# A change to a kernel

A Trainium2 kernel in raw Bass. Each change is traced through the code before it is run; then its result is given, and at the end why.

## The inputs

From the reference program:

~~~python
kernel_name = 'mk_seq_preln_d1_jaxref_r8_7d34bc'
_drawn_inputs = setup_inputs
def setup_inputs(seed: int=0):
    np.random.seed(seed)
    _w = jnp.asarray
    def _L0_attn_setup():
        import jax, jax.numpy as jnp
        import numpy as np
        key = jax.random.key(seed)
        k1, k2, k3 = jax.random.split(key, 3)
        N, S, D = (8, 256, 128)
        x = jax.random.normal(k1, (N, S, D), dtype=jnp.float32)
        std = np.sqrt(2.0 / D).astype(np.float32)
        w_lhs = jax.random.normal(k2, (1, 1, D), dtype=jnp.float32) * std
        w_rhs = jax.random.normal(k3, (1, 1, D), dtype=jnp.float32) * std
        return {'x': x, 'w_lhs': w_lhs, 'w_rhs': w_rhs}
    _L0_attn_in = _L0_attn_setup()
    def _L0_ffn_setup():
        import math
        import jax, jax.numpy as jnp
        import numpy as np
        TOP_K = 2
        _GELU_C = math.sqrt(2.0 / math.pi)
        def gelu_new(x):
            return 0.5 * x * (1.0 + jnp.tanh(_GELU_C * (x + 0.044715 * x * x * x)))
        key = jax.random.key(seed)
        ks = jax.random.split(key, 6)
        B, T, C, E, H = (2, 256, 128, 8, 512)
        s_in = 1.0 / math.sqrt(C)
        s_hid = 1.0 / math.sqrt(H)
        return {'x': jax.random.normal(ks[0], (B, T, C), dtype=jnp.float32), 'router_w': jax.random.normal(ks[1], (E, C), dtype=jnp.float32) * s_in, 'w_fc': jax.random.normal(ks[2], (E, C, H), dtype=jnp.float32) * s_in, 'b_fc': jax.random.normal(ks[3], (E, H), dtype=jnp.float32) * 0.02, 'w_proj': jax.random.normal(ks[4], (E, H, C), dtype=jnp.float32) * s_hid, 'b_proj': jax.random.normal(ks[5], (E, C), dtype=jnp.float32) * 0.02}
    _L0_ffn_in = _L0_ffn_setup()
    _d = {'L0_attn_x': _L0_attn_in['x'], 'L0_attn_w_lhs': _L0_attn_in['w_lhs'], 'L0_attn_w_rhs': _L0_attn_in['w_rhs'], 'L0_ffn_router_w': _L0_ffn_in['router_w'], 'L0_ffn_w_fc': _L0_ffn_in['w_fc'], 'L0_ffn_b_fc': _L0_ffn_in['b_fc'], 'L0_ffn_w_proj': _L0_ffn_in['w_proj'], 'L0_ffn_b_proj': _L0_ffn_in['b_proj']}
    _x0 = _d['L0_attn_x']
    _d['L0_attn_x'] = jax.random.normal(jax.random.fold_in(jax.random.key(seed), 1), (4, 1024, 128), dtype=_x0.dtype)
    del _x0
    return _d
def setup_inputs(seed=0):
    import zlib
    import numpy as np
    out = dict(_drawn_inputs(seed))
    spreads = {}
    factors = {'L0_ffn_b_fc': 6.116, 'L0_ffn_b_proj': 4.093}
    for name, (base, spread) in spreads.items():
        noise = np.random.default_rng([zlib.crc32(name.encode()), seed]).standard_normal(out[name].shape)
        drawn = base * np.exp(spread * noise) if base else spread * noise
        out[name] = jnp.asarray(drawn.astype(out[name].dtype))
    for name, factor in factors.items():
        out[name] = (out[name] * factor).astype(out[name].dtype)
    return out
~~~

## The kernel

This version passes the check below. Parts that the changes do not touch are left out, as marked.

~~~python
import math
from contextlib import ExitStack
import concourse.bass as bass
from concourse import mybir
P = 128
F32 = mybir.dt.float32
F32R = mybir.dt.float32r
F16 = mybir.dt.float16
U32 = mybir.dt.uint32
I32 = mybir.dt.int32
ALU = mybir.AluOpType
ACT = mybir.ActivationFunctionType
# ... lines 13 to 17 left out
def preln_attention_moe(nc, x, w_lhs, w_rhs, router_wT, w_fc, b_fc, w_proj, b_proj, out):
    NT = x.shape[1]
    D = x.shape[2]
    E = router_wT.shape[1]
    HID = w_fc.shape[2]
    HC = HID // P
    B = 4
    BT = NT // B
    S = BT * P
    N = NT * P
    K = 2
    ROW = D + 4
    NUMBER, FIRST_EXPERT, GATES = D, D + 1, D + 2
    H = 2
    W = H * P
    NB = 8
    FULL = 3 * NB
    NTILES = FULL + (K * N + E * (P - 1)) // P - H * FULL
    TURNS = -(-NTILES // NB)
    NTABLE = TURNS * NB
    for n in (2, 3, 4):
        assert (K * n * S - E * (W - 1)) // W >= (n - 1) * NB
    GROUPS = [slice(0, NB), slice(NB, 2 * NB), slice(2 * NB, FULL), slice(FULL, NTABLE)]
    ORDER = list(range(FULL - 4))
# ... lines 42 to 46 left out
    assert sorted(ORDER) == list(range(NTILES))
    NH = 4
    NR = 2 * NB
# ... lines 50 to 53 left out
    with ExitStack() as ctx:
# ... lines 55 to 58 left out
        TU = BT // 2
# ... lines 60 to 64 left out
        ROUNDS = [(b * BT + half * TU, b * BT + half * TU + TU) if b == B - 2 else (b * BT, (b + 1) * BT)
                  for b in range(B) for half in range(2 if b == B - 2 else 1)]
        ROUNDS_BY = [sum(stop <= (b + 1) * BT for _, stop in ROUNDS) for b in range(B)]
# ... lines 68 to 109 left out
        slots_in = sb("slots_in", [P, NB * H * ROW], F32)
# ... lines 111 to 138 left out
        before = sb("before", [P, P], F16)
# ... lines 140 to 158 left out
        digit = sb("digit", [P, NB], F32)
        digits = sb("digits", [P, TURNS, NB], F32)
        turn_number = sb("turn_number", [P, TURNS], F32)
        turn_experts = sb("turn_experts", [P, TURNS], I32)
# ... lines 163 to 168 left out
        xs_all = slots_in[:, :].rearrange("p (a h r) -> p a h r", a=NB, h=H)
        xs = [xs_all[:, a, :, :] for a in range(NB)]
# ... lines 171 to 176 left out
        row_gate = sb("row_gate", [P, NB, H], F32)
        gate_parts = sb("gate_parts", [P, NB, K, H], F32)
        chosen_row = sb("chosen_row", [P, NB, H], F32)
        bank = [ctx.enter_context(nc.psum_tensor(f"bank{i}", [P, 512], F32)) for i in range(2)]
# ... lines 181 to 199 left out
        wpr_in = sem("wpr_in")
# ... lines 201 to 231 left out
        again_shifted = sem("again_shifted")
# ... lines 233 to 254 left out
        ranks_kept = sem("ranks_kept")
# ... lines 256 to 267 left out
        table_made = sem("table_made")
        xs_in = [sem(f"xs_in{a}") for a in range(NB)]
        xT_made = sem("xT_made")
        first_turned = sem("first_turned")
        stepped = sem("stepped")
# ... lines 273 to 289 left out
        EXPS = 2 * BT
# ... lines 291 to 321 left out
        def exp_at(b, n):
            return EXPS * b + n + 1
# ... lines 324 to 332 left out
        def make_table(eng, link, settle, group):
            of = GROUPS[group]
            last_group = group + 1 == len(GROUPS)
# ... lines 336 to 354 left out
            if group == 0:
# ... lines 356 to 375 left out
            if not last_group:
                settle()
                link(eng.tensor_scalar(capped[:, :, :], per_expert[:, 1:3, :], float(NB), None, ALU.min))
                yield
            settle()
            if group:
# ... lines 382 to 416 left out
            turns = slice(of.start // NB, of.stop // NB)
            link(eng.tensor_tensor(digits[:, turns, :], e_.rearrange("p (i a) -> p i a", a=NB),
                                   digit[:, :].unsqueeze(1).to_broadcast([P, n // NB, NB]), ALU.mult))
            yield
            settle()
            link(eng.tensor_reduce(turn_number[:, turns], digits[:, turns, :], AX_X, ALU.add))
            yield
            settle()
            link(eng.tensor_copy(turn_experts[:, turns], turn_number[:, turns]))
            yield
            settle()
            if group == 0:
                link(eng.tensor_tensor(used[:, :], capped[:, 1, :], capped[:, 0, :], ALU.subtract))
                yield
                settle()
            elif not last_group:
                link(eng.tensor_tensor(used[:, :], used[:, :], capped[:, 1, :], ALU.add))
                yield
                settle()
                link(eng.tensor_tensor(used[:, :], used[:, :], capped[:, 0, :], ALU.subtract))
                yield
                settle()
            eng.scalar_tensor_tensor(out=tile_start[:, of], in0=e_, scalar=float(N), in1=last, op0=ALU.mult, op1=ALU.add).then_inc(table_made, 1)
        def halves_of(k):
            return H if ORDER[k] < FULL else 1
        def returned_by(k):
            return 16 * sum(halves_of(j) for j in range(k % NR, k, NR))
        def run_each_tile(load_experts, step, lag, between):
            opened = set()
            for k in range(NTILES):
                turn = ORDER[k] // NB
                if turn not in opened:
                    if 0 < turn < len(GROUPS):
                        between(turn)
                    load_experts(turn)
                    opened.add(turn)
                step(k, k % NB)
            for k in range(NTILES, NTILES + lag):
                step(k, k % NB)
        DIGIT = E.bit_length() - 1
        def no_experts(turn):
# ... lines 458 to 464 stand in the diff
            return (digits[turn] >> (DIGIT * place)) & (E - 1)
        def up_ps(k, c):
            return sc_ps[:, 2 * (k % 2) + c // 2, (c % 2) * W:(c % 2) * W + halves_of(k) * P]
        def tile_there(k):
            return 0 <= k < NTILES
        def up_at(k):
            return k + 1
        def turned_at(k):
            return max(k - 1, 1)
        LATE = NTILES - 5
        def down_done(k):
            return (late_down, k - LATE + 1) if k >= LATE else (stepped, k + 4)
        @block.sync
        def _(sp):
            sp.dma_start(res[:, 0:TU, :], x[:, 0:TU, :]).then_inc(x0_in, 16)
            sp.dma_start(res[:, TU:BT, :], x[:, TU:BT, :]).then_inc(x_in[0], 16)
            sp.dma_start(w_d[:, 0:1], w_lhs).then_inc(w_in, 16)
            sp.dma_start(w_d[:, 1:2], w_rhs).then_inc(w_in, 16)
            sp.dma_start(rwT[:, :], router_wT).then_inc(rw_in, 16)
            for b in range(1, B):
                sp.dma_start(res[:, b * BT:(b + 1) * BT, :], x[:, b * BT:(b + 1) * BT, :]).then_inc(x_in[b], 16)
            sp.dma_start(bfc[:, :, :], b_fc).then_inc(small_in, 16)
            sp.dma_start(bpr[:, :, :], b_proj.unsqueeze(0).to_broadcast([P, E, D])).then_inc(small_in, 16)
            sp.dma_start(raw_fc[:, :], w_fc.rearrange("c e h -> c (e h)")).then_inc(wfc_in, 16)
            sp.dma_start(raw_proj[:, :], w_proj.rearrange("p e c d -> p (e c d)")).then_inc(wpr_in, 16)
            sp.wait_ge(emptied, 32)
            for a in range(2):
                sp.wait_ge(dispatched[a], 16 * K * BT)
            sp.wait_ge(table_made, 1)
            def more_dispatched(group):
                if group < 3:
                    sp.wait_ge(dispatched[group - 1], 16 * K * 2 * BT)
                sp.wait_ge(table_made, group + 1)
            def load(k, a):
                rows = halves_of(k) * P
                start = sp.value_load(tile_start[0:1, ORDER[k]:ORDER[k] + 1], min_val=0, max_val=E * N - rows)
                if k >= NB:
                    if k < NB + 3:
                        sp.wait_ge(stepped, turned_at(k - NB))
                    sp.wait_ge(row_made, k - NB + 2)
                sp.dma_start(xs[a][:, 0:halves_of(k), :],
                             slots[bass.ds(start, rows), :].rearrange("(p h) r -> p h r", h=halves_of(k))).then_inc(xs_in[a], 16)
            run_each_tile(no_experts, load, 0, more_dispatched)
            for a in range(NR):
                sp.wait_ge(returned[a], 16 * sum(halves_of(k) for k in range(a, NTILES, NR)))
            both = results[0:K * N, :].rearrange("(p t k) d -> p t (k d)", p=P, k=K)
            for u in range(2 * B):
# ... lines 512 to 518 left out
        def _(pool):
# ... lines 520 to 538 left out
            for a in range(NB):
# ... lines 540 to 602 left out
            def dispatch(b, i):
                t, k = divmod(i, K)
                n = b * BT + t
                pool.wait_ge(h2lo_made, n // TU + 1)
                pool.wait_ge(meta_made, next(r for r, (_, stop) in enumerate(ROUNDS) if n < stop) + 1)
                if n == 0:
                    pool.wait_ge(emptied, 32)
                pool.indirect_dma_start(out=slots[:, :], out_offset=bass.IndirectOffsetOnAxis(ap=slot[:, n, k:k + 1], axis=0),
                                        in_=stage[:, b % 2, t, :], in_offset=None).then_inc(dispatched[b % 2], 16)
# ... lines 612 to 622 left out
            def dispatch_own(b, part):
                for i, n in enumerate(PACE_OWN):
                    if (i >= 2) != part:
                        continue
                    pool.wait_ge(exp_made, exp_at(b + 1, n))
                    dispatch(b, i)
            def dispatch_max(b):
                for i, n in enumerate(PACE_MAX):
                    pool.wait_ge(max_made, maxed_at(b + 2, n))
                    dispatch(b, len(PACE_OWN) + i)
            def dispatch_next(b, part):
                for i, n in enumerate(PACE_NEXT):
                    if i // 4 == part:
                        pool.wait_ge(exp_made, exp_at(b + 2, n))
                        dispatch(b, len(PACE_OWN) + len(PACE_MAX) + i)
            for u in range(4):
                scale(u)
            for b in range(B):
                if b == 1:
                    low_part(2)
                if b == 2:
                    dispatch_max(b - 2)
                    dispatch_next(b - 2, 0)
                if b == B - 1:
                    dispatch_max(b - 2)
                    gate_powers(ROUNDS_BY[b - 1] - 2)
                    dispatch_next(b - 2, 0)
                if b >= 1:
                    scale_ln2(2 * b - 1)
                if b >= 2:
                    dispatch_next(b - 2, 1)
                if b >= 1:
                    gate_powers(ROUNDS_BY[b - 1] - 1)
                if b == 1:
                    beside_sums(2 * b)
                    for i in range(3, EMPTY_PIECES):
                        low_part(i)
# ... lines 660 to 669 stand in the diff
                    pool.partition_all_reduce(peaks[:, :], peak[:, :], P, RMAX).then_inc(peaks_made, 1)
                if b + 2 < B:
                    scale(2 * b + 4)
                    scale(2 * b + 5)
                if b == 0:
                    low_part(0)
# ... lines 676 to 686 stand in the diff
                dispatch(B - 2, i)
            scale_ln2(2 * B - 1)
            for i in range(11, 15):
                dispatch(B - 2, i)
            gate_powers(len(ROUNDS) - 1)
            for i in range(15, SCATTERS):
                dispatch(B - 2, i)
            LAST_SCATTERS = {6: range(0, 8), 7: range(8, SCATTERS)}
            def give_back(k, a):
                pool.wait_ge(row_made, k + 1)
                pool.wait_ge(gated_made, k + 1)
                for h in range(halves_of(k)):
                    pool.indirect_dma_start(out=results[:, :], out_offset=bass.IndirectOffsetOnAxis(ap=result_row[a][:, h:h + 1], axis=0),
                                            in_=gated[a][h], in_offset=None).then_inc(returned[a], 16)
            def step(k, a):
                for i in LAST_SCATTERS.get(k, ()):
                    dispatch(B - 1, i)
                if k >= 4:
                    if k < NTILES - 6:
                        pool.wait_ge(stepped, up_at(k))
                    give_back(k - 4, (k - 4) % NR)
            run_each_tile(no_experts, step, 4, lambda group: None)
        @block.scalar
        def _(act):
            def normalise(u, t):
                act.wait_ge(shift_made, u + 1)
                b = u // 2
                if b >= 2:
                    act.wait_ge(av_done, attended_at(EXPS * (b - 1) - 1))
                act.activation(h_aug[:, b % 2, (u % 2) * TU + t, 0:D], res[:, token_tile(u, t), :], ACT.Identity,
                               bias=shift[:, u % 2, t:t + 1], scale=rstd[:, u % 2, t:t + 1]).then_inc(h_made, 1)
            def high_parts(u):
                act.wait_ge(h_turned, u + 1)
                b = u // 2
                cols = slice((u % 2) * HALF, (u % 2 + 1) * HALF)
                src = bank[u % 2 if u < 2 else 0][:, :]
# ... lines 723 to 730 left out
            def exponent(b, n):
                m = EXPS * b + n
                if n < SHIFTS:
                    act.wait_ge(shifted, shifted_at(b, n))
                else:
                    act.wait_ge(again_shifted, TU * b + n - SHIFTS + 1)
# ... lines 737 to 755 left out
            def split_weights(i):
                raw, hi, lo = piece(i)
                if i == 0:
                    act.wait_ge(scales_made, 1)
                act.activation(hi, raw, ACT.Copy, scale=scale_up[:, 0:1])
                act.activation(raw, raw, ACT.Copy, scale=scale_up[:, 0:1]).then_inc(w_scaled, 1)
            act.wait_ge(rw_in, 16)
            act.activation(rw_hi, rwT[:, :], ACT.Copy).then_inc(rwhi_made, 1)
            for t in range(TU):
                normalise(0, t)
            act.wait_ge(w_made, 1)
            for u in range(2):
                high_parts(u)
            for b in range(B):
                if b == 1:
                    split_weights(0)
                    split_weights(1)
                keep_again(b, 0)
                if b == 1:
                    split_weights(2)
                keep_again(b, 1)
                if b >= 1:
                    make_h2(2 * b - 2, 0)
                    make_h2(2 * b - 2, 1)
                keep_again(b, 2)
                if b >= 1:
                    make_h2(2 * b - 2, 2)
                keep_again(b, 3)
                if b >= 1:
                    make_h2(2 * b - 2, 3)
                keep_rows(2 * b)
                for n in range(BT):
                    exponent(b, n)
                    if n == 0 and b >= 1:
                        high_h2(2 * b - 2)
                    if n in (1, 2, 3, 4) and b + 1 < B:
                        u, t = divmod(2 * (n - 1), TU)
                        normalise(2 * b + 2 + u, t)
# ... lines 794 to 801 stand in the diff
                        if n == BT - 1:
# ... lines 803 to 809 stand in the diff
                    exponent(b, n)
            act.wait_ge(small_in, 32)
            digits = {}
            def copy_xT(k, a):
                if k < 2:
                    act.wait_ge(first_turned, k + 1)
                else:
                    act.wait_ge(stepped, turned_at(k))
                n = 2 * halves_of(k) * P
                act.activation(xT[:, a % NH, 0:n], bank[a % 2][:, :].bitcast(F16)[:, 0:n], ACT.Copy).then_inc(xT_made, 1)
            def gelu(k, a):
                e = expert_of(digits, k)
                act.wait_ge(stepped, up_at(k))
                if k >= NH:
                    act.wait_ge(*down_done(k - NH))
                for c in range(HC):
                    ins = act.activation(hid[:, a % NH, c, 0:halves_of(k) * P], up_ps(k, c), ACT.Gelu_apprx_tanh,
                                         bias=bfc[:, e, c:c + 1], scale=scale_down[:, 0:1])
                ins.then_inc(gelu_done, 1)
            def step(k, a):
                if tile_there(k + 2):
                    copy_xT(k + 2, (a + 2) % NB)
                if tile_there(k):
                    gelu(k, a)
                if k < 2:
                    make_h2(2 * B - 2, 2 + k)
                    if k == 1:
                        high_h2(2 * B - 2)
                if 2 <= k < 6:
                    make_h2(2 * B - 1, k - 2)
                    if k == 5:
                        high_h2(2 * B - 1)
            act.activation(gelu_ready[:, :], scale_down[:, 0:1], ACT.Gelu_apprx_tanh)
            act.wait_ge(table_made, 1)
            copy_xT(0, 0)
            copy_xT(1, 1)
            for t in range(2):
                make_h2(2 * B - 2, t)
            run_each_tile(expert_loader(act, digits), step, 0, lambda group: act.wait_ge(table_made, group + 1))
        @block.tensor
        def _(pe):
            def stay_busy(n):
                for _ in range(n):
# ... lines 853 to 888 left out
            def attend(b, n, parts=range(TU)):
                m = EXPS * b + n
                if 0 in parts:
                    pe.wait_ge(exp_made, m + 1)
                for t in parts:
                    mm = pe.matmul(att[:, t, 0:AUG], probT[:, m % RING, t * P:(t + 1) * P], h_aug[:, b % 2, exp_rows(n), :],
                                   start=(n % BT == 0 and t % 2 == 0), stop=(n % BT == BT - 1), skip_group_check=True)
                if m % GROUP == GROUP - 1 and TU - 1 in parts:
                    mm.then_inc(av_done, 1)
# ... lines 898 to 924 left out
            for b in range(B):
# ... lines 926 to 932 left out
                else:
                    pe.wait_ge(again_shifted, TU * b)
                    for t in range(TU):
                        attend(b - 1, 12, (t,))
                        route(b, (t,))
                    parts_made(2 * b + 1)
                    for t in range(TU):
                        attend(b - 1, 13, (t,))
# ... lines 941 to 951 left out
                if b >= 1:
                    attend(b - 1, 14)
# ... lines 954 to 960 left out
                if b >= 1:
                    attend(b - 1, 15)
# ... lines 963 to 983 left out
                attend(b, 0)
                pe.wait_ge(max_made, maxed_at(b, 9))
                shift_scores(3)
                if b == B - 1:
                    pe.wait_ge(exp_made, exp_at(b, 1))
                    rank_round(ROUNDS_BY[b - 1] - 2)
                attend(b, 1)
                pe.wait_ge(exp_made, exp_at(b, 1))
                if b == B - 1:
                    pe.wait_ge(ranks_kept, ROUNDS_BY[b - 1] - 1)
# ... lines 994 to 997 left out
                attend(b, 2)
                pe.wait_ge(max_made, maxed_at(b, 11))
                shift_scores(5)
                attend(b, 3)
                pe.wait_ge(exp_made, exp_at(b, 3))
                score(b, 13)
                shift_scores(6)
                pe.wait_ge(exp_made, exp_at(b, 4))
                score(b, 14)
                attend(b, 4)
                pe.wait_ge(max_made, maxed_at(b, 13))
                shift_scores(7)
                pe.wait_ge(exp_made, exp_at(b, 6))
                score(b, 15)
                pe.wait_ge(exp_made, exp_at(b, 5))
                if b >= 1:
                    rank_round(ROUNDS_BY[b - 1] - 1)
                attend(b, 5)
                attend(b, 6)
                pe.wait_ge(exp_made, exp_at(b, 7))
                turn_negs(2 * b + 1)
                attend(b, 7)
                pe.wait_ge(rows_made, 2 * b + 2)
                shift_scores(8)
                if b >= 1:
                    pe.wait_ge(ranks_kept, ROUNDS_BY[b - 1])
                spread_rows()
                if b + 1 < B:
                    turn_h(2 * b + 2)
                shift_scores(9)
                shift_scores(10)
                shift_scores(11)
                pe.wait_ge(res_made, 2 * b + 1)
                pe.wait_ge(lgpart_made, 2 * b + 1)
                attend(b, 8)
                attend(b, 9)
                attend(b, 10)
                if b + 1 < B:
# ... lines 1036 to 1042 stand in the diff
                pe.wait_ge(xs_in[a], 16 * (k // NB + 1))
                if k >= 2:
                    pe.wait_ge(xT_made, k - 1)
                o = bank[a % 2][:, :].bitcast(F16)
                w = halves_of(k) * P
                for part in range(2):
                    for h in range(halves_of(k)):
                        x = xs[a][:, h, :].bitcast(F16)[:, part * D:(part + 1) * D]
                        mm = pe.transpose(o[:, part * w + h * P:part * w + (h + 1) * P], x, ident16[:, :])
                if k < 2:
                    mm.then_inc(first_turned, 1)
            def up(k, a):
                e = expert[k] = expert_of(digits, k)
                pe.wait_ge(xT_made, k + 1)
                if k >= 2:
                    pe.wait_ge(gelu_done, k - 1)
                w = halves_of(k) * P
                for c in range(HC):
                    o = up_ps(k, c)
                    of = slice(c * P, (c + 1) * P)
                    pe.matmul(o, wfc_hi[:, e, of], xT[:, a % NH, 0:w], start=True, stop=False, skip_group_check=True)
                    pe.matmul(o, wfc_hi[:, e, of], xT[:, a % NH, w:2 * w], start=False, stop=False, skip_group_check=True)
                    mm = pe.matmul(o, wfc_lo[:, e, of], xT[:, a % NH, 0:w], start=False, stop=True, skip_group_check=True)
                mm.then_inc(stepped, 1)
            def down(k, a):
                e = expert.pop(k)
                pe.wait_ge(gelu_done, k + 1)
                if k == 0:
                    pe.wait_ge(res_made, 2 * B)
                    pe.wait_ge(lgpart_made, 2 * B)
                if k == 3:
                    pe.wait_ge(ranks_kept, len(ROUNDS))
                if k >= 2:
                    pe.wait_ge(biased_made, k - 1)
                for h in range(halves_of(k)):
                    rows = slice(h * P, (h + 1) * P)
                    o = av_ps[:, a % 2, h * D:(h + 1) * D]
                    for c in range(HC):
                        mm = pe.matmul(o, hid[:, a % NH, c, rows], wpr[:, e, c, :], start=(c == 0 and h == 0), stop=(c == HC - 1), skip_group_check=True)
                if k >= LATE:
                    mm.then_inc(late_down, 1)
# ... lines 1084 to 1102 stand in the diff
                if u < 2:
                    dve.wait_ge((x0_in, x_in[0])[u], 16)
                else:
                    dve.wait_ge(x_in[u // 2], 16)
                for t in range(TU):
                    ins = dve.bn_stats(stats[:, u % 2, t, :], res[:, token_tile(u, t), :])
                ins.then_inc(stats_made, 1)
                dve.wait_ge(stats_made, u + 1)
                if u >= 2:
                    dve.wait_ge(mean_turned, u - 1)
                for t in range(TU):
                    ins = dve.bn_aggr(moments[:, u % 2, t, :], stats[:, u % 2, t, :])
                ins.then_inc(moments_made, 1)
                dve.wait_ge(moments_made, u + 1)
                if u >= 4:
                    dve.wait_ge(rstd_made, u - 3)
                dve.tensor_scalar(var_eps[:, u % 4, :], moments[:, u % 2, :, 1], EPS, None, ALU.add).then_inc(var_made, 1)
            def take_spread(u):
                dve.wait_ge(var_made, u + 1)
                dve.wait_ge(rstd_made, u + 1)
                at = slice((u % 2) * TU, (u % 2 + 1) * TU)
                dve.tensor_tensor(spread[:, (u // 2) % 2, at], var_eps[:, u % 4, :], rstd[:, u % 2, :], ALU.mult).then_inc(spread_made, 1)
            def low_parts(u):
                dve.wait_ge(hThi_made, u + 1)
                dve.wait_ge(qhi_made, u + 1)
                b = u // 2
                cols = slice((u % 2) * HALF, (u % 2 + 1) * HALF)
                src = bank[u % 2 if u < 2 else 0][:, :]
                dve.tensor_tensor(hT_lo[:, b % 2, cols], src, hT_hi[:, b % 2, cols].bitcast(F32), ALU.subtract).then_inc(hTlo_made, 1)
                dve.scalar_tensor_tensor(out=q_lo[:, b % 2, cols], in0=src, scalar=w_d[:, 2:3], in1=q_hi[:, b % 2, cols].bitcast(F32),
                                         op0=ALU.mult, op1=ALU.subtract).then_inc(qlo_made, 1)
            def keep_hrw(b):
                dve.wait_ge(hrw_made, b + 1)
                o = route_bank(b)[:, 0:2 * BT * E].rearrange("p (t j e) -> p t e j", j=2, e=E)
                dve.tensor_reduce(h_aug[:, b % 2, :, D + 1:AUG], o, AX_X, ALU.add).then_inc(hrw_kept, 1)
                dve.wait_ge(hrw_kept, b + 1)
# ... lines 1139 to 1163 left out
            def row_max(b, n):
                r, c = BLOCKS[n]
                if n in SCORED_WITH:
                    dve.wait_ge(shifted, shifted_at(b, SCORED_WITH[n]))
                else:
                    dve.wait_ge(scored, scored_at(b, n))
                dve.tensor_reduce(neg_piece[:, r // TU, r % TU, c:c + 1], block_bank(n), AX_X, ALU.max, negate=True).then_inc(max_made, 1)
            def shift_again(b, r):
                dve.wait_ge(rows_spread, b + 1)
                dve.wait_ge(again_kept, TU * b + r + 1)
                dve.tensor_tensor(again[:, r, :], again[:, r, :], bank[1][:, :], ALU.add).then_inc(again_shifted, 1)
# ... lines 1175 to 1186 left out
            def add_attention(u):
                b, half = divmod(u, 2)
                dve.wait_ge(av_done, attended_at(EXPS * b + (7, 15)[half]))
# ... lines 1190 to 1219 left out
            def split_h2(u):
                b = u // 2
                dve.wait_ge(h2hi_made, u + 1)
                part = stage[:, b % 2, (u % 2) * TU:(u % 2 + 1) * TU, :].bitcast(F16)
                dve.tensor_tensor(part[:, :, D:2 * D], h2[:, :, :], part[:, :, 0:D], ALU.subtract).then_inc(h2lo_made, 1)
# ... lines 1225 to 1235 left out
            def picks(r):
                mine = within(r)
                n = mine.stop - mine.start
                logits = lg[:, mine, :]
                dve.wait_ge(lg_made, ROUNDS[r][1] // TU)
                if r >= 1:
                    dve.wait_ge(ranked, r)
                for k in range(K):
                    p, top, number = pick[k][:, mine, :], best[:, mine, k], first_id[k][:, mine]
                    route_settle()
                    route_link(dve.tensor_reduce(top, logits, AX_X, ALU.max))
                    yield
                    route_settle()
                    route_link(dve.tensor_tensor(p, logits, bc(top, n), ALU.is_equal))
                    yield
                    route_settle()
                    route_link(dve.scalar_tensor_tensor(out=p, in0=p, scalar=-2.0 * E, in1=expert_id[:, mine, :],
                                                        op0=ALU.mult, op1=ALU.add))
                    yield
                    route_settle()
                    route_link(dve.tensor_reduce(number, p, AX_X, ALU.min))
                    yield
                    route_settle()
                    route_link(dve.tensor_tensor(p, p, bc(number, n), ALU.is_equal))
                    yield
                    if k == 0:
                        route_settle()
                        route_link(dve.scalar_tensor_tensor(out=logits, in0=p, scalar=-3e38, in1=logits, op0=ALU.mult, op1=ALU.add))
                        yield
                route_settle()
                first, second = (pick[k][:, mine, :].rearrange("p (a t) e -> p a t e", t=TU) for k in range(K))
                dve.tensor_tensor(taken[:, halves(r), 0:TU, :], first, second, ALU.add).then_inc(taken_made, 1)
# ... lines 1268 to 1276 left out
            def keep_ranks(r):
# ... lines 1278 to 1285 left out
                dve.tensor_tensor(next_slot[:, :], next_slot[:, :], rank_ps[:, n - E:n], ALU.add).then_inc(ranks_kept, 1)
# ... lines 1287 to 1298 left out
                dve.wait_ge(gate_exp, r + 1)
                route_link(dve.tensor_scalar(gate_sum[:, mine], gate2[:, mine], 1.0, None, ALU.add))
                route_settle()
                if b >= 2:
                    dve.wait_ge(dispatched[b % 2], 16 * K * BT * (b // 2))
                dve.reciprocal(rows[:, :, GATES], gate_sum[:, mine]).then_inc(slots_made, 1)
                dve.wait_ge(slots_made, 4 * r + 3)
                dve.tensor_tensor(rows[:, :, GATES + 1], rows[:, :, GATES], gate2[:, mine], ALU.mult).then_inc(slots_made, 1)
                dve.wait_ge(slots_made, 4 * r + 4)
                dve.tensor_scalar(rows[:, :, FIRST_EXPERT], first_id[0][:, mine], 2.0 * E, None, ALU.add)
                dve.tensor_copy(rows[:, :, NUMBER], row_id[:, at]).then_inc(meta_made, 1)
            first_table = make_table(dve, note, settle, 0)
            dve.memset(busy[:, :], 1.0).then_inc(busy_made, 1)
            for u in range(2):
                take_stats(u)
            dve.wait_ge(w_in, 32)
            dve.tensor_tensor(w_d[:, 2:3], w_d[:, 0:1], w_d[:, 1:2], ALU.mult).then_inc(w_made, 1)
            dve.wait_ge(rwhi_made, 1)
            dve.tensor_tensor(rw_lo, rwT[:, :], rw_hi.bitcast(F32), ALU.subtract).then_inc(rwlo_made, 1)
            dve.wait_ge(consts, N_CONSTS)
            take_spread(0)
            dve.wait_ge(shift_made, 2)
            for t in range(TU):
                dve.tensor_scalar(h_aug[:, 0, TU + t, 0:D], res[:, token_tile(1, t), :], rstd[:, 1, t:t + 1], shift[:, 1, t:t + 1],
                                  ALU.mult, ALU.add).then_inc(second_h_made, 1)
            take_spread(1)
            low_parts(0)
            low_parts(1)
            def steps(of, n):
                for _ in range(n):
                    next(of, None)
            for b in range(B):
                for n in range(8):
                    if b == 0 or n >= 1:
                        row_max(b, n)
# ... lines 1334 to 1347 stand in the diff
                    take_stats(3)
                if b >= 1:
                    add_attention(2 * b - 1)
                row_max(b, 9)
                if b >= 1:
                    add_logits(2 * b - 1)
                else:
                    find_peaks(0)
                row_max(b, 10)
                if b >= 1:
                    if b == B - 1:
                        keep_ranks(ROUNDS_BY[b - 1] - 2)
                        find_slots(ROUNDS_BY[b - 1] - 2)
                    split_h2(2 * b - 2)
                    take_stats2(2 * b - 1)
                else:
                    find_peaks(1)
                    find_peaks(2)
                row_max(b, 11)
                if b >= 1:
                    take_moments2(2 * b - 1)
                    choose = picks(ROUNDS_BY[b - 1] - 1)
                    steps(choose, 3)
                else:
                    find_peaks(3)
                row_max(b, 12)
                if b >= 1:
                    steps(choose, 5)
                else:
                    find_peaks(4)
                    find_peaks(5)
                row_max(b, 13)
                if b >= 1:
                    steps(choose, 5)
                else:
                    find_peaks(6)
                row_max(b, 14)
                if b == 0:
                    find_peaks(7)
                row_max(b, 15)
                join_max(2 * b + 1)
                if b >= 1:
                    find_gap(ROUNDS_BY[b - 1] - 1)
                    keep_ranks(ROUNDS_BY[b - 1] - 1)
                if b == 0:
                    join_peaks()
                if b + 1 < B:
                    take_spread(2 * b + 2)
# ... lines 1396 to 1434 stand in the diff
                    split_h2(2 * b - 1)
                    take_stats2(2 * b)
                    take_moments2(2 * b)
                    add_logits(2 * b)
            dve.wait_ge(table_made, 1)
            second_table = make_table(dve, note, settle, 1)
            steps(second_table, 8)
            add_attention(2 * B - 1)
            add_logits(2 * B - 1)
            late_table = make_table(dve, note, settle, 2)
            small_table = make_table(dve, note, settle, 3)
            last = len(ROUNDS) - 1
            choose = picks(last)
            digits = {}
            def keep_rows(k, a):
                dve.wait_ge(xs_in[a], 16 * (k // NB + 1))
                if k >= NB:
                    dve.wait_ge(gated_made, k - NB + 1)
                if k >= NR:
                    dve.wait_ge(returned[k % NR], returned_by(k))
                n, at = halves_of(k), ORDER[k]
                e, slot_rows = of_expert[:, at:at + 1], xs[a][:, 0:n, :]
                first_expert = slot_rows[:, :, FIRST_EXPERT]
                dve.scalar_tensor_tensor(out=gate_parts[:, a, 0, 0:n], in0=first_expert, scalar=e, in1=slot_rows[:, :, GATES],
                                         op0=ALU.is_equal, op1=ALU.mult)
                dve.scalar_tensor_tensor(out=gate_parts[:, a, 1, 0:n], in0=first_expert, scalar=e, in1=slot_rows[:, :, GATES + 1],
                                         op0=ALU.not_equal, op1=ALU.mult)
                dve.scalar_tensor_tensor(out=chosen_row[:, a, 0:n], in0=first_expert, scalar=e, in1=slot_rows[:, :, NUMBER],
                                         op0=ALU.not_equal, op1=ALU.add).then_inc(row_parts, 1)
                dve.wait_ge(row_parts, k + 1)
                dve.tensor_tensor(row_gate[:, a, 0:n], gate_parts[:, a, 0, 0:n], gate_parts[:, a, 1, 0:n], ALU.add)
                dve.tensor_tensor(result_row[k % NR][:, 0:n], chosen_row[:, a, 0:n], spare_row[:, at, 0:n], ALU.max).then_inc(row_made, 1)
            def add_bias(k, a):
                e, n = expert_of(digits, k), halves_of(k)
                dve.wait_ge(*down_done(k))
# ... lines 1470 to 1479 left out
            def step(k, a):
# ... lines 1481 to 1483 left out
                if 1 <= k < 4:
                    steps(choose, (5, 5, 3)[k - 1])
                if k == 3:
                    find_gap(last)
                    split_h2(2 * B - 2)
                if k < 5:
                    steps(second_table, (3, 4, 4, 2, 20)[k])
# ... lines 1491 to 1493 left out
                if k == 7:
                    split_h2(2 * B - 1)
                if 8 <= k < 12:
                    steps(late_table, (8, 8, 8, 20)[k - 8])
                if 12 <= k < 16:
                    steps(small_table, (8, 8, 8, 20)[k - 12])
                if tile_there(k):
                    keep_rows(k, a)
                if k >= 3:
                    add_bias(k - 3, (a - 3) % NB)
                    gate(k - 3, (a - 3) % NB)
            run_each_tile(expert_loader(dve, digits), step, 3, lambda group: dve.wait_ge(table_made, group + 1))
# ... lines 1506 to 1544 left out
~~~

## The check

Each version is built for the chip and then run in the instruction-level simulator with its race detector on. The run must end, and the outputs must be finite and agree with the reference within bounds. A version can fail by a data race, a semaphore race, a deadlock, NaN or inf, wrong values, a read of memory that it has not written, or a refusal by the build. The simulator fills memory that was never written with NaN and refuses most reads of bytes that still belong to an earlier tile. The race detector takes semaphore waits and drains, with what follows from them, as order. Queue order serves between TensorE's matmuls and transposes, except in the row-tile case below; on another engine it does not order a compute instruction's write after an earlier compute instruction's read, whatever the distance. It also counts as data races, when nothing orders them, two engines on one PSUM bank and 32-partition quadrant, reads included; two matmuls from different row tiles of one tiling mode into one bank and quadrant; and two Pool instructions in which different Q7 cores both read or both write the same 16 partitions, the cores being counted from each operand's start partition. A wait on an engine's compute instruction covers its earlier compute instructions. Most reads of SBUF or PSUM bytes last written under another tensor's name are refused, padding included.

## Change 1, to the kernel above

~~~diff
--- before.py
+++ after.py
@@ -458,7 +458,8 @@
             pass
         def expert_loader(engine, digits):
             def load_experts(turn):
-                digits[turn] = engine.value_load(turn_experts[0:1, turn:turn + 1], min_val=0, max_val=E ** NB - 1)
+                if turn not in digits:
+                    digits[turn] = engine.value_load(turn_experts[0:1, turn:turn + 1], min_val=0, max_val=E ** NB - 1)
             return load_experts
         def expert_of(digits, k):
             turn, place = divmod(ORDER[k], NB)
@@ -660,10 +661,12 @@
                     clear_empty()
                     for half in range(2):
                         store_empty(half)
-                if b == B - 2:
+                if b == B - 1:
+                    dispatch(B - 2, 0)
                     beside_sums(2 * b)
                     for i in range(EMPTY_PIECES, PIECES):
                         low_part(i)
+                if b >= 1 and b + 1 < B:
                     dispatch_own(b - 1, 0)
                 if b == 0:
                     pool.wait_ge(peak_made, 1)
@@ -676,11 +679,9 @@
                     low_part(1)
                 if b + 1 < B:
                     scale_ln2(2 * b)
-                if b == 1:
-                    dispatch_own(b - 1, 0)
                 if b >= 1 and b + 1 < B:
                     dispatch_own(b - 1, 1)
-            for i in range(5):
+            for i in range(1, 5):
                 dispatch(B - 2, i)
             scale_ln2(2 * B - 2)
             for i in range(5, 11):
@@ -794,8 +795,8 @@
                         normalise(2 * b + 2 + u, t + 1)
                     if n in (3, 5) and b == 1:
                         split_weights((n + 3) // 2)
-                    if n in (3, 5, 7) and b == B - 2:
-                        split_weights((n + 7) // 2)
+                    if n in (1, 2, 3) and b == B - 1:
+                        split_weights(4 + n)
                     if n >= BT - 2 and b >= 1:
                         for t in (0, 1) if n == BT - 2 else (2, 3):
                             make_h2(2 * b - 1, t)
@@ -803,7 +804,7 @@
                             high_h2(2 * b - 1)
                 keep_rows(2 * b + 1)
                 for n in range(BT, EXPS):
-                    if n == BT + 1 and b + 1 < B:
+                    if n == BT + 2 and b + 1 < B:
                         high_parts(2 * b + 2)
                     if n == BT + 5 and b + 1 < B:
                         high_parts(2 * b + 3)
@@ -1036,7 +1037,7 @@
                     parts_made(2 * b + 2)
                     turn_h(2 * b + 3)
                 attend(b, 11)
-            for n in range(12, EXPS):
+            for n in (12, 13):
                 attend(B - 1, n)
             digits, expert = {}, {}
             def turn_slots(k, a):
@@ -1084,19 +1085,25 @@
             def step(k, a):
                 if tile_there(k + 2):
                     turn_slots(k + 2, (a + 2) % NB)
-                if tile_there(k):
+                if 0 < k < NTILES:
                     up(k, a)
                 if k >= 2:
                     down(k - 2, (a - 2) % NB)
                 if k == 4:
                     pe.wait_ge(biased_made, 2)
                     rank_round(len(ROUNDS) - 1)
+            load_experts = expert_loader(pe, digits)
             pe.wait_ge(w_split, PIECES)
-            pe.wait_ge(wpr_in, 16)
             pe.wait_ge(table_made, 1)
+            pe.wait_ge(again_shifted, TU * B)
             turn_slots(0, 0)
             turn_slots(1, 1)
-            run_each_tile(expert_loader(pe, digits), step, 2, lambda group: pe.wait_ge(table_made, group + 1))
+            attend(B - 1, 14)
+            load_experts(0)
+            up(0, 0)
+            attend(B - 1, 15)
+            pe.wait_ge(wpr_in, 16)
+            run_each_tile(load_experts, step, 2, lambda group: pe.wait_ge(table_made, group + 1))
         @block.vector
         def _(dve):
             def take_stats(u):
@@ -1334,14 +1341,16 @@
                     if b >= 1 and n == 1:
                         take_moments2(2 * b - 2)
                     if b == B - 1 and 1 <= n < 5:
-                        steps(early, (1, 2, 2, 2)[n - 1])
+                        if n == 1:
+                            early = picks(ROUNDS_BY[b - 1] - 2)
+                        steps(early, (2, 3, 3, 5)[n - 1])
                     if b == B - 1 and n == 5:
                         find_gap(ROUNDS_BY[b - 1] - 2)
                 join_max(2 * b)
                 if b < 2:
                     take_stats((2, 6)[b])
                 if b == B - 1:
-                    steps(first_table, 7)
+                    steps(first_table, 10)
                 row_max(b, 8)
                 if b == 0:
                     keep_hrw(0)
@@ -1396,39 +1405,38 @@
                     take_spread(2 * b + 3)
                 if b < 2:
                     take_stats((4, 7)[b])
-                if b == B - 2:
-                    dve.wait_ge(ranks_kept, ROUNDS_BY[1])
-                    steps(first_table, 5)
                 if b == B - 1:
-                    steps(first_table, 8)
+                    steps(first_table, 20)
                 add_attention(2 * b)
                 for r in range(TU) if b == B - 1 else (0, 1):
                     shift_again(b, r)
                 if b == B - 1:
-                    steps(first_table, 20)
                     find_slots(ROUNDS_BY[b - 1] - 1)
+                if b == B - 2:
+                    dve.wait_ge(ranks_kept, 2)
+                    steps(first_table, 3)
                 if b + 1 < B:
-                    if b == 1:
+                    if b >= 1:
                         split_h2(2 * b - 1)
                     low_parts(2 * b + 2)
+                if b == B - 2:
+                    steps(first_table, 3)
+                if b + 1 < B:
                     for r in (2, 3):
                         shift_again(b, r)
+                if b == B - 2:
+                    steps(first_table, 3)
                 if b == 0:
                     take_stats(5)
                 if b + 1 < B:
                     low_parts(2 * b + 3)
                 if b == 0:
                     find_scales()
-                if b == B - 2:
-                    split_h2(2 * b - 1)
                 if 1 <= b < B - 1:
                     find_slots(b - 1)
                 if b + 1 < B:
+                    row_max(b + 1, 0)
                     add_logits(2 * b)
-                    if b == B - 2:
-                        early = picks(ROUNDS_BY[b] - 2)
-                        steps(early, 6)
-                    row_max(b + 1, 0)
                     take_stats2(2 * b)
                     keep_hrw(b + 1)
                 if b == B - 1:
~~~

### Trace

1. The diff, hunk by hunk.
 - `load_experts`: skips `value_load` of `turn_experts` when `turn` is already in `digits`.
 - Pool, loop over b: `beside_sums(2 * b)` and `low_part(EMPTY_PIECES..)` move from b = 2 to b = 3, after a new `dispatch(B - 2, 0)`; `dispatch_own(b - 1, 0)` now runs for b = 1, 2 before the scaling.
 - Pool: the later `dispatch_own(0, 0)` for b = 1 goes; the tail loop becomes `range(1, 5)`.
 - Scalar: `split_weights` 5, 6, 7 move from b = 2 (n = 3, 5, 7) to b = 3 (n = 1, 2, 3); `high_parts(2b+2)` moves from n = 9 to n = 10.
 - Tensor: `attend(3, 14)`, `attend(3, 15)` move past `turn_slots(0)`, `turn_slots(1)` and around `up(0, 0)`; a wait `again_shifted >= TU * B` appears; `wpr_in` is awaited later.
 - Vector: `picks` of round `ROUNDS_BY[2] - 2` starts in b = 3; `first_table` steps are redistributed; `split_h2`, `row_max(b+1, 0)`, `add_logits` are reordered.

2. Constants. x is (4, 1024, 128), so N = 4096 and NT = 32; BT = 8, TU = 4, EXPS = 16. ROUNDS are (0,8), (8,16), (16,20), (20,24), (24,32), five rounds; ROUNDS_BY = [1, 2, 4, 5]. At b = 3, `ROUNDS_BY[b-1] - 2` = 2. FULL = 24, NTILES = 24 + (8192 + 1016)//128 - 48 = 24 + 71 - 48 = 47; TURNS = 6.

3. Does the `digits` guard skip a needed load? On the tensor queue `load_experts(0)` runs before `up(0, 0)`, and `run_each_tile` later opens turn 0 again and skips it. Tiles of turn 0 use the same register value. `digits` on scalar and vector starts empty, so those load every turn once. `expert` and `digits` are made before `load_experts` is built. Closed.

4. Does `up(0, 0)` run once? The guard in step is `0 < k < NTILES`, so tile 0 is excluded and 1..46 run. `stepped` counts: up(0) gives 1, then step(0) turns slot 2, step(1) turns slot 3 and runs up(1). `up_at(k)` = k + 1 and `turned_at(k)` = max(k - 1, 1): turned_at(2) = 1 is met by up(0), but the transpose of tile 2 is issued in step(0), after up(0) now. Previously step(0) issued turn_slots(2) and then up(0), so `stepped >= 1` covered that transpose. This is a suspicion to follow.

5. Who waits on `turned_at(2)`? Scalar `copy_xT(2, 2)` waits `stepped >= turned_at(2)` = 1 and reads `bank[0]`; it is in scalar step(0) before `gelu(0)`. The tensor order is now turn_slots(0), turn_slots(1), attend 14, load, up(0) with `stepped` -> 1, attend 15, wait `wpr_in`, then step(0): turn_slots(2), no up, no down. Then step(1): turn_slots(3), up(1) with `stepped` -> 2. The transpose of tile 2 into `bank[0]` therefore comes after the increment to 1, and `turn_slots(2)` increments nothing, since `if k < 2: mm.then_inc(first_turned, 1)`.

6. Is that closed elsewhere? In the old code the formula fits: step(k) issues turn_slots(k+2) then up(k), raising `stepped` to k + 1, so tile j's transpose is covered at j - 1 = turned_at(j). For j = 2 the value is 1. In the new code up(1) is the first increment after tile 2's transpose, at value 2, while the formula still demands 1. For j = 3: transpose in step(1) before up(1), value 2, still covered. So only tile 2 is broken. `turned_at` and `copy_xT` stand unchanged and no other wait precedes the read in `copy_xT`.

7. Could scalar be held by something else? Its sequence is copy_xT(0), copy_xT(1), make_h2(6, 0..1), then `run_each_tile` step(0): copy_xT(2). Those make_h2 lines are left out, but they can only depend on earlier work such as attention of `u` = 6; nothing printed makes them depend on `turn_slots(2)`. `turn_slots(2)` itself waits `xT_made >= 1` and `xs_in[2]`; these order the copy of tile 0 before the transpose, not the transpose before the copy of tile 2.

8. What does the engine do? After up(0) completes, `stepped` is 1; scalar may read `bank[0]` while tensor is still on attend(3, 15), the `wpr_in` wait or the transposes. Scalar read and TensorE write are on the same bank and quadrants with no ordering. The Trainium skill's PSUM page says two engines on one bank and quadrant at once raise PSUM_COLLISION, and the printed check counts such a pair as a data race. If scalar ran first it would copy tile 0's transposes into `xT` slot 2 as well, but the missing order comes first.

9. The same `turned_at` on the sync queue: `load(k)` for k = 8, 9, 10 waits `turned_at(0)` = 1, `turned_at(1)` = 1, `turned_at(2)` = 1, and the DMA overwrites `xs[2]` for k = 10, which `turn_slots(2)` reads. It also waits `row_made >= 4`, which is vector's, from keep_rows(3); that itself waits on `xs_in` and on vector's own `row_parts`. So the load into `xs[2]` has the same missing order against the transpose of tile 2, though it is far in time.

10. Other places. Pool `dispatch(2, 0)` at b = 3 is followed by `range(1, 5)`, so each scatter of block 2 from 0 is issued once. `dispatch_own(0, 0)` and `dispatch_own(1, 0)` still run once each. `dispatch(2, 0)` waits `meta_made` for n = 16, round 2 (value 3); vector makes it by find_slots(2) at b = 3 after row_max(3, 10), and rank_round(2) comes from tensor after `exp_at(3, 1)`. Scalar's exponents of b = 3 wait on `shifted` there, and split_weights waits on `scales_made`; whether the vector reaches find_slots(2) before needing anything from this pool position depends on left-out lines. `w_split >= PIECES` is met later in either case.

11. Vector `picks` totals: each k = 0 has six yields and k = 1 five, then the tail, 2 + 3 + 3 + 5 = 13 steps against 12 `next` calls needed. `picks(r)` waits `lg_made` for ROUNDS[2][1] = 20, value 5, from add_logits(4), issued at b = 2. `first_table` takes 3 + 3 + 3 at b = 2, 10, then 20 in b = 3, which runs it out as before. Tensor `attend(3, 14)` waits `exp_made`; scalar does not depend on `up(0)` before it has finished the exponents. No cycle shows in the printed lines.

12. Weighing. The certain fault is steps 5 to 8: the wait of `copy_xT(2, 2)` at `stepped >= 1` no longer covers the transpose of tile 2 into `bank[0]`, and this holds on any schedule the race detector considers. Lesser: the reuse of `xs[2]` in step 9. The forecast is a data race on the PSUM bank between TensorE's transpose and ScalarE's copy.

Verdict before the run: it fails with a data race (chance of passing: 5 in 100).

### Result

The version failed with a data race.

~~~text
PsumBankConflict: PSUM bank conflict (core 0): Activation READ(bank0) and the earlier PE WRITE(bank0) both use PSUM bank 0, partitions 0-31, and nothing orders them: the earlier instruction is PE instruction #708 and engine Activation is only synchronized with PE instructions through #700.
Prior Instruction I-4950 :  PE Matmult out=[dt.float16@bank0_set+384:[[1024, 128], [1, 128]]] in=[dt.float16@ident16_set:[[128, 128], [1, 128]], dt.float16@slots_in_set+1448:[[4224, 128], [1, 128]]] start_tensor_calc=True stop_tensor_calc=True is_transpose=True tile_size=(128, 128) tile_position=(0, 0) 
Current Instruction I-2190 : ACT Activation wait:S[stepped]>=1 out=[dt.float16@h_all_set+1024:[[4384, 128], [1, 512]]] in=[dt.float16@bank0_set:[[1024, 128], [1, 512]], 0, 1, 0] func=ActivationFunctionType.Copy  update:S[xT_made]++1
~~~

## Trying a fix

Steps 5 to 8 found this fault, and step 9 its twin on `xs[2]`. The Activation waits only for `stepped>=1`, reaching PE #700, while the transpose into bank0 is PE #708. The first increment after that transpose is the one from `up(1, 1)`, to 2, so `turned_at(2)` must be 2; this one line serves both users.

~~~diff
--- before.py
+++ after.py
@@ -472,5 +472,5 @@
             return k + 1
         def turned_at(k):
-            return max(k - 1, 1)
+            return max(k - 1, 2)
         LATE = NTILES - 5
         def down_done(k):
~~~

`stepped` reaches 2 only when `up(1, 1)` ends, after the transposes of tiles 2 and 3, so both the copy and the loads 8 to 10 are covered. That matmul needs `xT_made >= 2`, which `copy_xT(0, 0)` and `copy_xT(1, 1)` give before the new wait, and no gelu, so no cycle shows. Later tiles keep their counts. The remaining risk is a second fault of the large reordering, in lines left out, that the first one hid. Chance of passing: 82 in 100.

The patched version passed the check.

The run confirms that the raised wait removes the race; it was not run on a chip. The patch cures the fault with more order than needed: `copy_xT(2, 2)` and `gelu(0, 0)` behind it now wait for `up(1, 1)`, giving up that overlap. "must be 2" is too strong: an increment on tile 2's transpose would serve. "its twin on `xs[2]`" is likely false, since `row_made >= 4` covers that load.

## Why change 1 failed

Of the queue that raises the semaphore, a counting wait by itself covers only the instructions up to the increment that it counts. Before the change, `up(0)` followed `turn_slots(2)` in step 0, which protected the copy. The rule comes from the message and the stated check. A chip could be harmed too: the PSUM page of the Trainium skill says such accesses collide without arbitration, and an early copy would read the wrong tile (not run).

The trace in hindsight. The forecast before the first run was right. Steps 4 to 6 decided it.

Step 9 is likely false where it says "the same missing order against the transpose of tile 2". `keep_rows(3)` follows `split_h2(2 * B - 2)` on the vector queue, which waits `h2hi_made` 7. Scalar calls `high_h2(2 * B - 2)` only after `gelu(1)`, which waits `stepped >= 2`. So `row_made >= 4` likely covers that transpose; the increment inside `high_h2` is left out.

Step 10 also says that `split_weights` waits on `scales_made`; the printed wait stands under `if i == 0`, so the moved calls 5 to 7 do not execute it. Steps 7 and 10 rested on left-out lines, step 7 with a guess about `make_h2`. The patched version keeps the reorderings, so step 10's doubt about the moved Pool and vector work is settled for the simulator.

To carry over. When a producer that raises a counting semaphore is moved ahead of other instructions on its queue, recheck each wait value that relied on its increment to cover them, above all for the first trips where a formula is clamped.
